# Move the low half of the gated output's bf16 split (z_lo, ZS, YF, zl_ready) from GpSimd to the vector engine

A Trainium2 kernel in raw Bass, reviewed for correctness before it was run.

## The reference

~~~python
import numpy as np
import jax
import jax.numpy as jnp
def _softmax(x, axis=-1):
    return jax.nn.softmax(x, axis=axis)
def _gelu(x):
    return jax.nn.gelu(x, approximate=True)
def _silu(x):
    return jax.nn.silu(x)
def _sigmoid(x):
    return jax.nn.sigmoid(x)
def _layernorm(x, axis=-1, eps=1e-05):
    m = jnp.mean(x, axis=axis, keepdims=True)
    v = jnp.var(x, axis=axis, keepdims=True)
    return (x - m) / jnp.sqrt(v + eps)
def _scatter_add(tgt, idx, src, axis=0):
    return tgt.at[idx].add(src)
def _segment_sum(src, seg, n):
    return jax.ops.segment_sum(src, seg, n)
kernel_name = 'mk_macaron_d1_jaxref_r8_d34b66'
def setup_inputs(seed: int=0):
    np.random.seed(seed)
    _w = jnp.asarray
    def _L0_attn_setup():
        import jax, jax.numpy as jnp
        import numpy as np
        from jax import lax
        H, KVH, D, CHUNK = (32, 8, 128, 128)
        ROPE_THETA = 10000.0
        RMS_EPS = 1e-05
        def _rope_tables(L):
            inv_freq = 1.0 / ROPE_THETA ** (jnp.arange(0, D, 2, dtype=jnp.float32) / D)
            ang = jnp.arange(L, dtype=jnp.float32)[:, None] * inv_freq
            cos = jnp.concatenate([jnp.cos(ang), jnp.cos(ang)], axis=-1)[:, None, :]
            sin = jnp.concatenate([jnp.sin(ang), jnp.sin(ang)], axis=-1)[:, None, :]
            return (cos, sin)
        def _apply_rope(x, cos, sin):
            half = D // 2
            rot = jnp.concatenate([-x[..., half:], x[..., :half]], axis=-1)
            return x * cos + rot * sin
        key = jax.random.key(seed)
        ks = jax.random.split(key, 10)
        B, L, HID = (1, 512, 512)
        s = lambda fan: 1.0 / np.sqrt(fan)
        return {'hidden_states': jax.random.normal(ks[0], (B, L, HID), jnp.float32), 'Wq': jax.random.normal(ks[1], (H * D, HID), jnp.float32) * s(HID), 'Wk': jax.random.normal(ks[2], (KVH * D, HID), jnp.float32) * s(HID), 'Wv': jax.random.normal(ks[3], (KVH * D, HID), jnp.float32) * s(HID), 'Wo': jax.random.normal(ks[4], (HID, H * D), jnp.float32) * s(H * D), 'Wg': jax.random.normal(ks[5], (H * D, HID), jnp.float32) * (s(HID) * 2 ** (-2.5)), 'Win': jax.random.normal(ks[6], (H, HID), jnp.float32) * s(HID), 'dt_bias': jnp.zeros((H,), jnp.float32), 'A_log_bias': jnp.log(jax.random.uniform(ks[7], (H,), jnp.float32, 1.0, 16.0)), 'gnorm_w': jnp.ones((D,), jnp.float32)}
    _L0_attn_in = _L0_attn_setup()
    def _L0_ffn_setup():
        import jax, jax.numpy as jnp
        import numpy as np
        K_TOP = 8
        key = jax.random.key(seed)
        k1, k2, k3 = jax.random.split(key, 3)
        B, S, H, E = (4, 512, 512, 64)
        hidden_states = jax.random.normal(k1, (B, S, H), dtype=jnp.float32)
        router_weight = jax.random.normal(k2, (E, H), dtype=jnp.float32)
        router_bias = jnp.zeros((E,), dtype=jnp.float32)
        expert_bias = jax.random.normal(k3, (E, H), dtype=jnp.float32) * 0.1
        return {'hidden_states': hidden_states, 'router_weight': router_weight, 'router_bias': router_bias, 'expert_bias': expert_bias}
    _L0_ffn_in = _L0_ffn_setup()
    _d = {'L0_attn_hidden_states': _L0_attn_in['hidden_states'], 'L0_attn_Wq': _L0_attn_in['Wq'], 'L0_attn_Wk': _L0_attn_in['Wk'], 'L0_attn_Wv': _L0_attn_in['Wv'], 'L0_attn_Wo': _L0_attn_in['Wo'], 'L0_attn_Wg': _L0_attn_in['Wg'], 'L0_attn_Win': _L0_attn_in['Win'], 'L0_attn_dt_bias': _L0_attn_in['dt_bias'], 'L0_attn_A_log_bias': _L0_attn_in['A_log_bias'], 'L0_attn_gnorm_w': _L0_attn_in['gnorm_w'], 'L0_ffn_router_weight': _L0_ffn_in['router_weight'], 'L0_ffn_router_bias': _L0_ffn_in['router_bias'], 'L0_ffn_expert_bias': _L0_ffn_in['expert_bias']}
    _x0 = _d['L0_attn_hidden_states']
    _d['L0_attn_hidden_states'] = jax.random.normal(jax.random.fold_in(jax.random.key(seed), 1), (1, 2048, 512), dtype=_x0.dtype)
    del _x0
    return _d
def reference(L0_attn_hidden_states, L0_attn_Wq, L0_attn_Wk, L0_attn_Wv, L0_attn_Wo, L0_attn_Wg, L0_attn_Win, L0_attn_dt_bias, L0_attn_A_log_bias, L0_attn_gnorm_w, L0_ffn_router_weight, L0_ffn_router_bias, L0_ffn_expert_bias):
    def _L0_attn_ref(hidden_states, Wq, Wk, Wv, Wo, Wg, Win, dt_bias, A_log_bias, gnorm_w):
        import jax, jax.numpy as jnp
        import numpy as np
        from jax import lax
        H, KVH, D, CHUNK = (32, 8, 128, 128)
        ROPE_THETA = 10000.0
        RMS_EPS = 1e-05
        def _rope_tables(L):
            inv_freq = 1.0 / ROPE_THETA ** (jnp.arange(0, D, 2, dtype=jnp.float32) / D)
            ang = jnp.arange(L, dtype=jnp.float32)[:, None] * inv_freq
            cos = jnp.concatenate([jnp.cos(ang), jnp.cos(ang)], axis=-1)[:, None, :]
            sin = jnp.concatenate([jnp.sin(ang), jnp.sin(ang)], axis=-1)[:, None, :]
            return (cos, sin)
        def _apply_rope(x, cos, sin):
            half = D // 2
            rot = jnp.concatenate([-x[..., half:], x[..., :half]], axis=-1)
            return x * cos + rot * sin
        B, L, HID = hidden_states.shape
        NC = L // CHUNK
        q = (hidden_states @ Wq.T).reshape(B, L, H, D)
        k = (hidden_states @ Wk.T).reshape(B, L, KVH, D)
        v = (hidden_states @ Wv.T).reshape(B, L, KVH, D)
        cos, sin = _rope_tables(L)
        q = _apply_rope(q, cos, sin)
        k = _apply_rope(k, cos, sin)
        k = jnp.repeat(k, H // KVH, axis=2)
        v = jnp.repeat(v, H // KVH, axis=2)
        dt = jax.nn.softplus(hidden_states @ Win.T + dt_bias)
        A = -jnp.exp(A_log_bias)
        g = dt * A
        def chunked(t):
            return t.transpose(0, 2, 1, 3).reshape(B, H, NC, CHUNK, D)
        qc, kc = (chunked(q), chunked(k))
        xc = chunked(v * dt[..., None])
        gc = g.transpose(0, 2, 1).reshape(B, H, NC, CHUNK)
        G = jnp.cumsum(gc, axis=-1)
        scores = jnp.einsum('bhnid,bhnjd->bhnij', qc, kc)
        idx = jnp.arange(CHUNK)
        causal = idx[:, None] >= idx[None, :]
        decay = jnp.where(causal, jnp.exp(G[..., :, None] - G[..., None, :]), 0.0)
        y_intra = jnp.einsum('bhnij,bhnjd->bhnid', scores * decay, xc)
        Glast = G[..., -1:]
        k_dec = kc * jnp.exp(Glast - G)[..., None]
        cstates = jnp.einsum('bhnjd,bhnje->bhnde', k_dec, xc)
        chunk_decay = jnp.exp(G[..., -1])
        def step(state, inp):
            dec, cs = inp
            return (state * dec + cs, state)
        init = jnp.zeros((B, H, D, D), hidden_states.dtype)
        _, prev = lax.scan(step, init, (chunk_decay.transpose(2, 0, 1)[..., None, None], cstates.transpose(2, 0, 1, 3, 4)))
        prev = prev.transpose(1, 2, 0, 3, 4)
        y_inter = jnp.einsum('bhnid,bhnde->bhnie', qc * jnp.exp(G)[..., None], prev)
        y = (y_intra + y_inter).reshape(B, H, L, D).transpose(0, 2, 1, 3)
        rms = jnp.sqrt(jnp.mean(jnp.square(y), axis=-1, keepdims=True) + RMS_EPS)
        y = y / rms * gnorm_w
        gate = (hidden_states @ Wg.T).reshape(B, L, H, D)
        y = y * (gate * jax.nn.sigmoid(gate))
        return y.reshape(B, L, H * D) @ Wo.T
    def _L0_ffn_ref(hidden_states, router_weight, router_bias, expert_bias):
        import jax, jax.numpy as jnp
        import numpy as np
        K_TOP = 8
        B, S, H = hidden_states.shape
        E = router_weight.shape[0]
        T = B * S
        flat = hidden_states.reshape(T, H)
        logits = jnp.einsum('th,eh->te', flat, router_weight) + router_bias
        scores = jax.nn.softmax(logits, axis=-1)
        topk_w, topk_idx = jax.lax.top_k(scores, K_TOP)
        w_sum = topk_w.sum(axis=-1, keepdims=True)
        w_dense = jnp.zeros((T, E), dtype=scores.dtype).at[jnp.arange(T)[:, None], topk_idx].add(topk_w)
        bias_mix = jnp.einsum('te,eh->th', w_dense, expert_bias)
        out = flat * w_sum + bias_mix
        return out.reshape(B, S, H)
    x = L0_attn_hidden_states
    x = x + 0.5 * _L0_ffn_ref(_layernorm(x, axis=-1), L0_ffn_router_weight, L0_ffn_router_bias, L0_ffn_expert_bias)
    x = x + _L0_attn_ref(_layernorm(x, axis=-1), L0_attn_Wq, L0_attn_Wk, L0_attn_Wv, L0_attn_Wo, L0_attn_Wg, L0_attn_Win, L0_attn_dt_bias, L0_attn_A_log_bias, L0_attn_gnorm_w)
    x = x + 0.5 * _L0_ffn_ref(_layernorm(x, axis=-1), L0_ffn_router_weight, L0_ffn_router_bias, L0_ffn_expert_bias)
    return x
_drawn_inputs = setup_inputs
def setup_inputs(seed=0):
    import zlib
    import numpy as np
    out = dict(_drawn_inputs(seed))
    spreads = {'L0_attn_dt_bias': (0.0, 0.8),
     'L0_attn_gnorm_w': (1.0, 0.6),
     'L0_ffn_router_bias': (0.0, 0.8)}
    factors = {'L0_attn_Win': 2.755, 'L0_attn_A_log_bias': 3.496}
    for name, (base, spread) in spreads.items():
        noise = np.random.default_rng([zlib.crc32(name.encode()), seed]).standard_normal(out[name].shape)
        drawn = base * np.exp(spread * noise) if base else spread * noise
        out[name] = jnp.asarray(drawn.astype(out[name].dtype))
    for name, factor in factors.items():
        out[name] = (out[name] * factor).astype(out[name].dtype)
    return out
~~~

## The kernel before

This version passed the check below.

Parts that the change does not touch are left out, as marked.

~~~python
from collections import namedtuple
from contextlib import ExitStack
import numpy as np
import concourse.bass as bass
from concourse import mybir
F32 = mybir.dt.float32
BF16 = mybir.dt.bfloat16
ALU = mybir.AluOpType
ACT = mybir.ActivationFunctionType
AX = mybir.AxisListType
P = 128
HID = 512
KT = HID // P
H, KVH = 32, 8
G = H // KVH
L = 2048
NCH = L // P
BLK = 4
TB = BLK * P
NB = L // TB
NE = 64
TOPK = 8
EPS = 1e-5
FAR = 1.0e30
GW = G * P
NPIECE = 2 + 3 * G
PK, PQ, PV_, PG, PO = 0, 1, 1 + G, 2 + G, 2 + 2 * G
NFILL = 2 + 2 * G
PEEL = 3
FILLS = {0: {"A": 0, "B": 1, "C": 2}, 1: {"A": 3, "B": 4, "C": 5}, 2: {"A": 6, "B": 7}, 3: {"A": 8, "B": 9}}
EARLY_BANK = (1, 7, 1, 7, 1, 7, 0, 1, 0, 1)
EARLY_AFTER = {2: 0, 3: 1, 4: 2, 5: 3, 7: 4, 8: 6, 9: 7}
T_PARTS = (("turn", 0, 0, 4), ("turn", 1, 0, 4), ("turn", 2, 0, 4), ("second", 0, 0, 4), ("turn", 3, 0, 2), ("dt", 0, 0, 1), ("turn", 3, 2,
           2), ("second", 1, 0, 4), ("dt", 1, 0, 1), ("second", 2, 0, 4), ("dt", 2, 0, 1), ("second", 3, 0, 4), ("dt", 3, 0, 1))
T_ORDER = [(kind, f, first + i) for kind, f, first, count in T_PARTS for i in range(count)]
T_BANK = (2, 3, 6)
HI = {9: (0, 1), 10: (2, 3), 11: (4, 5), 12: (6, 7), 13: (8, 9), 17: (10, 11), 18: (12, 13)}
GATES_STEP = 13
LO_POOL = {n: HI[n][:1] for n in HI if n < NCH}
LO_DVE = {n: HI[n][1:] if n < NCH else HI[n] for n in HI}
SUMS_STEP = {4: 2, 6: 3}
SEND_STEP = {5: 2, 7: 3}
LOADS = {3: (0, 1), 9: (2, 3), 10: (4, 5), 11: (6, 7), 12: (8, 9), 13: (10, 11), 17: (12, 13)}
POOL_LO = [i for n in sorted(LO_POOL) for i in LO_POOL[n]]
DVE_LO = [i for n in sorted(LO_DVE) for i in LO_DVE[n]]
# ... lines 46 to 58 left out
def build(nc, x, cos, sin, masks, wall, rwt, rb, eb2, wint, dtb, alog, gn, out):
    rows_dram = nc.dram_tensor("rows_dram", (NCH, KVH, GW), F32).ap()
    with ExitStack() as ctx:
        def sb(name, shape, dt=F32):
            return ctx.enter_context(nc.sbuf_tensor(name, shape, dt))
        class Sem:
            def __init__(self, name, per=0, before=0, free=0):
                self.sem = ctx.enter_context(nc.semaphore(name))
# ... lines 67 to 70 left out
        ACC = sb("ACC", [P, NCH, HID])
        def memory(stack, tensors):
            return [stack.enter_context(nc.sbuf_tensor(name, shape, dt)) for name, shape, dt in tensors]
        def expert_memory(stack, e):
            XT, LG, MX, W = memory(stack, ((e + "XT", [P, 2, BLK, HID], F32), (e + "LG", [P, BLK, NE], F32), (e + "MX", [P, BLK, TOPK], F32),
# ... lines 76 to 80 left out
        with ExitStack() as over:
            FINAL = expert_memory(over, "T")
        XTH = sb("XTH", [P, KT, L], BF16)
        XTL = sb("XTL", [P, KT, L], BF16)
        COS = sb("COS", [P, L])
        SIN = sb("SIN", [P, L])
        WH = sb("WH", [P, NPIECE, HID], BF16)
        WL = sb("WL", [P, NPIECE, HID], BF16)
        STAGE = sb("STAGE", [P, 2, HID])
        EG = sb("EG", [P, NCH * H])
        WJ = sb("WJ", [P, NCH * H])
        DT = sb("DT", [P, NCH * H])
        DCH = sb("DCH", [P, NCH * H])
        NG = sb("NG", [P, NCH * H])
        ROWS = sb("ROWS", [P, 2, GW])
        AFTER = sb("AFTER", [P, P])
        IDF = sb("IDF", [P, P])
        IDB = sb("IDB", [P, P], BF16)
        HALF = sb("HALF", [P, G])
        EPSC = sb("EPSC", [P, G])
        GNH = sb("GNH", [P, 1])
        RWT = sb("RWT", [P, KT, NE])
        RB = sb("RB", [P, NE])
        CONST = sb("CONST", [P, 4 * P])
        BS = sb("BS", [P, 2, 2, BLK, 6])
        MV = sb("MV", [P, 2, 2, BLK, 2])
        VE = sb("VE", [P, 2, 2, BLK])
        RSTD = sb("RSTD", [P, 2, 2, BLK])
        NMR = sb("NMR", [P, 2, 2, BLK])
        DTB = sb("DTB", [P, H])
        ALOG = sb("ALOG", [P, H])
        BANK = [ctx.enter_context(nc.psum_tensor(f"B{i}", [P, 512], F32)) for i in range(8)]
        RING = (BANK[1], BANK[3], BANK[0])
        B_S, B_PV, B_IN, B_CS, B_OUT = BANK[2], *BANK[4:8]
# ... lines 115 to 134 left out
        with ExitStack() as over:
            FIRST = expert_memory(over, "F")
            WINF, WINH, WINL, GN, XN = memory(over, (
                ("WINF", [P, KT, H], F32), ("WINH", [P, KT, H], BF16), ("WINL", [P, KT, H], BF16),
                ("GN", [P, 1], F32), ("XN", [P, BLK, HID], F32)))
        PF = sb("PF", [P, GW])
        PH = sb("PH", [P, GW], BF16)
        PL = sb("PL", [P, GW], BF16)
        ZS = sb("ZS", [P, 2, GW], BF16)
        WVF = sb("WVF", [P, G, P])
        WVH = sb("WVH", [P, GW], BF16)
        WVL = sb("WVL", [P, GW], BF16)
        YF = sb("YF", [P, GW])
        SS = sb("SS", [P, G])
        RM = sb("RM", [P, G])
        RR = sb("RR", [P, G])
        ZT = sb("ZT", [P, 2, 2, GW], BF16)
        ST = sb("ST", [P, GW])
        STH = sb("STH", [P, GW], BF16)
        STL = sb("STL", [P, GW], BF16)
# ... lines 155 to 157 left out
        QH, QL = two("QH", [P, G, TB], BF16), two("QL", [P, G, TB], BF16)
        K2, KD2 = two("K2", [P, 2, TB], BF16), two("KD2", [P, 2, TB], BF16)
        VF, VH, VL = two("VF", [P, TB]), two("VH", [P, TB], BF16), two("VL", [P, TB], BF16)
        QS = sb("QS", [P, 2, TB])
        QF = sb("QF", [P, G, TB])
# ... lines 163 to 167 left out
        KF = sb("KF", [P, TB])
        EARLY = [W[:, i:i + 2, :].rearrange("p i n -> p (i n)").bitcast(F32) for W in (WH, WL) for i in (PO, PO + 2)]
        LTF, TRIF, ONES, NGT = (CONST[:, i * P:(i + 1) * P] for i in range(4))
# ... lines 171 to 253 left out
        def _(sp):
# ... lines 255 to 270 left out
            def load_piece(g, i, before):
                if g or i >= 6:
                    signal, k = wl_of(((i - 2) if g or i >= 8 else i - 6) % NPIECE)
                    sp.wait_ge(signal.sem, signal.at(before if i < 2 else g, k))
                sp.dma_start(STAGE[:, i % 2, :], wall[g, i] if isinstance(g, int)
                             else wall[bass.ds(g, 1), i].rearrange("a p n -> (a p) n")).then_inc(w_landed[i % 2].sem, 16)
# ... lines 277 to 294 left out
            def turn_z(g, n):
                sp.wait_ge(zl_ready.sem, zl_ready.at(g, n))
                sp.wait_ge(out_full.sem, out_full.at(g, n - 2))
                sp.dma_start_transpose(ZT[:, n % 2, :, :].rearrange("p a (h t) -> p (a h) t", h=G),
                                       ZS[:, :, :].rearrange("p a e -> p (a e)")).then_inc(z_turned.sem, 16)
            def turn_keys(g, b):
                sp.wait_ge(ql_ready.sem, ql_ready.at(g, 3 * b))
                sp.wait_ge(cs_full.sem, cs_full.at(g, cs_event(4 * (b - 1) - 1)))
                sp.dma_start_transpose(KD2[b % 2][:, :, :].rearrange("p a (s d) -> p (a s) d", d=P),
# ... lines 304 to 345 left out
        def dve_stats(dve, w, f, chunks=range(BLK)):
# ... lines 347 to 350 left out
            A = chunks_of(f)
            for i in chunks:
# ... lines 353 to 356 left out
                if f >= NB:
                    dve.wait_ge(out_free.sem, out_free.at(KVH - 1, (f - NB) * BLK + i))
                nc.vector.bn_stats(BS[:, w, f % 2, i, :], A[:, i, :]).then_inc(f_bs[w].sem, 1)
            if BLK - 1 not in chunks:
# ... lines 361 to 397 left out
        def pe_turn(pe, f, chunks=range(BLK)):
            A = chunks_of(f)
            for i in chunks:
# ... lines 401 to 404 left out
                else:
                    pe.wait_ge(out_free.sem, out_free.at(KVH - 1, (f - NB) * BLK + i))
                if f < NB:
                    t_free(pe, "turn", f, i)
                elif f == NB and i:
                    pe.wait_ge(f_xnt.sem, f_xnt.at(NB, i - 1))
                elif f == NB + 1 and i < 2:
                    pe.wait_ge(st_ready.sem, st_ready.at(KVH - 1, cs_event(NCH - 2)))
                elif f > NB:
                    pe.wait_ge(f_xnt.sem, f_xnt.at(f, i - 2))
# ... lines 415 to 425 left out
        def pe_logits(pe, f, chunks=range(BLK)):
# ... lines 427 to 432 left out
            elif f == NB + 1:
                pe.wait_ge(out_free.sem, out_free.at(KVH - 1, NCH - BLK - 1))
            else:
                pe.wait_ge(f_wtc.sem, f_wtc.at(f - 2, 0))
# ... lines 437 to 464 left out
        def dve_weigh(dve, f):
# ... lines 466 to 479 left out
            dve.wait_ge(f_hi.sem, f_hi.at(f, 0))
            nc.vector.tensor_tensor(e.WHL[:, :, NE:2 * NE], e.WU[:, :, :], e.WHL[:, :, 0:NE], ALU.subtract).then_inc(f_lo.sem, 1)
        def act_exp(act, f):
            e = expert(f)
# ... lines 484 to 488 left out
        def pe_weights(pe, f):
# ... lines 490 to 492 left out
            WTP = logits(f)[:, 0:256].bitcast(BF16)
# ... lines 494 to 500 left out
        def pe_mix(pe, f, chunks=range(BLK)):
# ... lines 502 to 504 left out
            if f == NB:
                pe.wait_ge(lows_ready.sem, 3)
                pe.wait_ge(inter_read.sem, inter_read.at(KVH - 1, in_event(NCH - 1)))
                pe.wait_ge(z_ready.sem, z_ready.at(KVH - 1, NCH - 1))
            for i in chunks:
                if f == NB and i >= 2:
                    pe.wait_ge(out_free.sem, out_free.at(KVH - 1, (NCH - 2, NCH - 3)[i - 2]))
                elif f == NB + 1 and i == BLK - 1:
                    pe.wait_ge(out_free.sem, out_free.at(KVH - 1, NCH - 1))
                elif f > NB + 1 and i >= 2:
                    pe.wait_ge(f_part.sem, 2 * (f - NB - 2) + i - 1)
# ... lines 516 to 547 left out
        def pool_added(pool, f, chunks):
            A = chunks_of(f)
# ... lines 550 to 568 left out
        def act_normalise(act, f, chunks=range(BLK)):
            act.wait_ge(f_nmr[1].sem, f_nmr[1].at(f, 0))
            A = chunks_of(f)
# ... lines 572 to 588 left out
        def dve_turned2(dve, f, chunks=range(BLK)):
            for i in chunks:
                dve.wait_ge(f_xth.sem, f_xth.at(f, i))
                tok = f * TB + i * P
                nc.vector.tensor_tensor(XTL[:, :, tok:tok + P], t_bank("second", f, i)[:, :].rearrange("p (k t) -> p k t", k=KT),
                                        XTH[:, :, tok:tok + P], ALU.subtract).then_inc(f_xtl.sem, 1)
        def pe_dt(pe, f):
            t_free(pe, "dt", f, 0)
# ... lines 597 to 605 left out
        BH = BLK * H
# ... lines 607 to 623 left out
        def dve_series(dve, q, part):
            X, E, R, S, Y = (pair(T, q) for T in (DT, EG, WJ, DCH, NG))
# ... lines 626 to 680 left out
        def _(pe):
# ... lines 682 to 691 left out
            def fill(g, b, item, n, fresh, gw):
# ... lines 693 to 696 left out
                if fresh:
                    piece = item if item <= PV_ else PG + KT - 1
                    pe.wait_ge(wh_ready.sem, wh_ready.at(gw, piece))
                    if item <= PV_:
                        signal, k = wl_of(piece)
                        pe.wait_ge(signal.sem, signal.at(gw, k))
                if item < PV_:
                    for k in range(KT):
# ... lines 705 to 713 left out
                else:
                    t = t0 + (item - PG) * P
                    if fresh and item == PG:
# ... lines 717 to 719 left out
                        for k in range(KT):
                            signal, i = wl_of(PG + k)
                            pe.wait_ge(signal.sem, signal.at(gw, i))
                            ins = nc.tensor.matmul(into[:, :], XTH[:, k, t:t + P], WL[:, PG + k, :], start=False, stop=k == KT - 1)
                        ins.then_inc(ring_full.sem, 1)
# ... lines 725 to 729 left out
            def scores(g, n):
                b, s = divmod(n, BLK)
                par, t = b % 2, s * P
                if s == 0:
                    pe.wait_ge(qh_ready.sem, qh_ready.at(g, 5 * b + 4))
                    pe.wait_ge(ql_ready.sem, ql_ready.at(g, 3 * b + 2))
                    pe.wait_ge(ql2_ready.sem, ql2_ready.at(g, 2 * b + 1))
                pe.wait_ge(p_ready.sem, p_ready.at(g, n - 1))
                mm3(B_S[:, :], K2[par][:, 0, t:t + P], K2[par][:, 1, t:t + P], QH[par][:, :, t:t + P], QL[par][:, :, t:t + P],
                        True, True).then_inc(scores_full.sem, 1)
            def read_state(g, n):
                b, s = divmod(n, BLK)
                par, t = b % 2, s * P
                if n % NCH:
                    pe.wait_ge(inter_read.sem, inter_read.at(g, in_event(n - 1)))
                    pe.wait_ge(sth_ready.sem, sth_ready.at(g, cs_event(n - 1)))
                    pe.wait_ge(stl_ready.sem, stl_ready.at(g, cs_event(n - 1)))
                    for h in range(G):
                        c = slice(h * P, (h + 1) * P)
                        ins = mm3(B_IN[:, c], QH[par][:, h, t:t + P], QL[par][:, h, t:t + P], STH[:, c], STL[:, c], True, True)
                    ins.then_inc(inter_full.sem, 1)
            def attend(g, n):
                b, s = divmod(n, BLK)
                par, t = b % 2, s * P
                pe.wait_ge(z_ready.sem, z_ready.at(g, n - 1))
                pe.wait_ge(ph_ready.sem, ph_ready.at(g, n))
                pe.wait_ge(pl_ready.sem, pl_ready.at(g, n))
                if s == 0:
                    pe.wait_ge(v_ready.sem, v_ready.at(g, b))
# ... lines 759 to 763 left out
                if n % NCH == NCH - 1:
                    return
                pe.wait_ge(st_ready.sem, st_ready.at(g, cs_event(n - 1)))
                pe.wait_ge(wvh_ready.sem, wvh_ready.at(g, cs_event(n)))
                pe.wait_ge(wvl_ready.sem, wvl_ready.at(g, cs_event(n)))
                if s == 0:
                    pe.wait_ge(keys_turned.sem, 16 * keys_turned.at(g, b))
                mm3(B_CS[:, :], KD2[par][:, 0, t:t + P], KD2[par][:, 1, t:t + P], WVH[:, :], WVL[:, :], True, True).then_inc(cs_full.sem, 1)
            def project_out(g, n, last=False):
                into = out_bank(n, last)
                if last and n >= NCH - BLK:
                    pe.wait_ge(ring_free.sem, ring_free.at(g, use_of(NB - 1, NFILL - 1)))
                    pe.wait_ge(out_free.sem, out_free.at(g, n - 2))
                else:
                    pe.wait_ge(out_free.sem, out_free.at(g, n - 1))
                pe.wait_ge(z_turned.sem, 16 * z_turned.at(g, n))
                if n % NCH == 0:
# ... lines 781 to 785 left out
                    for h in range(G):
                        c = slice(h * P, (h + 1) * P)
                        signal, k = wl_of(PO + h)
                        pe.wait_ge(signal.sem, signal.at(g, n // NCH * signal.per + k))
                        ins = nc.tensor.matmul(into[:, :], ZT[:, n % 2, 0, c], WL[:, PO + h, :], start=False, stop=h == G - 1)
                    ins.then_inc(out_full.sem, 1)
# ... lines 792 to 873 left out
            def step(g, n, last):
# ... lines 875 to 883 left out
                if g == 0 and n in SUMS_STEP:
                    pe.wait_ge(out_free.sem, out_free.at(0, n - 3))
                    pe_sums(pe, SUMS_STEP[n])
                read_state(g, n)
# ... lines 888 to 902 left out
                if last and n == NCH - 4:
                    pe.wait_ge(out_free.sem, out_free.at(g, 2 * BLK + 1))
                    pe_turn(pe, NB, (0,))
                if last and n == NCH - 3:
# ... lines 907 to 935 left out
        def _(act):
# ... lines 937 to 951 left out
            def swap(g, b, j, use):
                sl = (j + 1) % 2
                act.wait_ge(ring_full.sem, ring_full.at(g, use))
                act.wait_ge(qf_ready.sem, qf_ready.at(g, 5 * b + j - (2 if j else 1)))
                nc.scalar.activation(QS[0:64, sl, :], bank(g, use)[64:128, :], ACT.Copy)
                nc.scalar.activation(QS[64:128, sl, :], bank(g, use)[0:64, :], ACT.Copy).then_inc(swap_ready.sem, 1)
            def hi(g, b, j):
                act.wait_ge(qf_ready.sem, qf_ready.at(g, 5 * b + j))
                act.wait_ge(inter_full.sem, inter_full.at(g, in_event(4 * (b - 1) - 1)))
                if j:
# ... lines 962 to 965 left out
            def values(g, b, use):
                act.wait_ge(ring_full.sem, ring_full.at(g, use))
                act.wait_ge(intra_full.sem, intra_full.at(g, 4 * (b - 1) - 1))
                act.wait_ge(wvf_ready.sem, wvf_ready.at(g, cs_event(4 * (b - 1) - 1)))
                nc.scalar.activation(VF[b % 2][:, :], bank(g, use)[:, :], ACT.Copy)
                nc.scalar.activation(VH[b % 2][:, :], bank(g, use)[:, :], ACT.Copy).then_inc(v_ready.sem, 1)
            def gate_slot(b, s):
                return G2[:, s + b % 2 * (s == BLK - 1), :]
            def gate(g, b, s, use):
                act.wait_ge(ring_full.sem, ring_full.at(g, use))
                act.wait_ge(z_ready.sem, z_ready.at(g, 4 * (b - (2 if s == BLK - 1 else 1)) + s))
                nc.scalar.activation(gate_slot(b, s), bank(g, use)[:, :], ACT.Tanh, scale=0.5).then_inc(tanh_ready.sem, 1)
            def decay(g, n):
                act.wait_ge(rows_masked.sem, rows_masked.at(g, n))
                act.wait_ge(ph_ready.sem, ph_ready.at(g, n - 1))
                act.wait_ge(pl_ready.sem, pl_ready.at(g, n - 1))
                for h in range(G):
                    c = slice(h * P, (h + 1) * P)
                    ins = nc.scalar.activation(PF[:, c], ROWS[:, n % 2, c], ACT.Exp, bias=tab(NG, g, n)[:, h:h + 1], scale=-1.0)
                ins.then_inc(decay_ready.sem, 1)
            def p_hi(g, n):
                act.wait_ge(p_ready.sem, p_ready.at(g, n))
                act.wait_ge(intra_full.sem, intra_full.at(g, n - 1))
                nc.scalar.activation(PH[:, :], PF[:, :], ACT.Copy).then_inc(ph_ready.sem, 1)
            def wv_hi(g, n):
                if n % NCH == NCH - 1:
                    return
                act.wait_ge(wvf_ready.sem, wvf_ready.at(g, cs_event(n)))
                act.wait_ge(cs_full.sem, cs_full.at(g, cs_event(n - 1)))
                nc.scalar.activation(WVH[:, :], WVF[:, :, :].rearrange("p h e -> p (h e)"), ACT.Copy).then_inc(wvh_ready.sem, 1)
            def state_hi(g, n):
                if n % NCH == NCH - 1:
                    return
                act.wait_ge(st_ready.sem, st_ready.at(g, cs_event(n)))
                act.wait_ge(inter_full.sem, inter_full.at(g, in_event(n)))
                nc.scalar.activation(STH[:, :], ST[:, :], ACT.Copy).then_inc(sth_ready.sem, 1)
            def square(g, n):
                if n % NCH:
                    act.wait_ge(y_ready.sem, y_ready.at(g, in_event(n)))
                else:
                    act.wait_ge(intra_full.sem, intra_full.at(g, n))
                    act.wait_ge(zl_ready.sem, zl_ready.at(g, n - 1))
                act.wait_ge(rm_ready.sem, rm_ready.at(g, n - 1))
                for h in range(G):
                    ins = nc.scalar.activation(YF[:, h * P:(h + 1) * P], B_PV[:, h * P:(h + 1) * P], ACT.Square,
                                               scale=float(P) ** -0.5, accum_out=SS[:, h:h + 1])
                ins.then_inc(ss_ready.sem, 1)
            def z_hi(g, n):
                act.wait_ge(z_ready.sem, z_ready.at(g, n))
                if n or g:
                    act.wait_ge(z_turned.sem, 16 * z_turned.at(g, n - 1))
                nc.scalar.activation(ZS[:, 0, :], YF[:, :], ACT.Copy).then_inc(zh_ready.sem, 1)
            def both(i):
                split_hi(0, i)
# ... lines 1020 to 1201 left out
        def _(pool):
            def split_lo(g, i):
                pool.wait_ge(wh_ready.sem, wh_ready.at(g, i))
                nc.gpsimd.tensor_tensor(WL[:, i, :], EARLY[i - 2] if g == 0 and 2 <= i < 6 else STAGE[:, i % 2, :], WH[:, i, :],
                                        ALU.subtract).then_inc(wl_of(i)[0].sem, 1)
            def times_sin(g, b, j):
                sl = (j + 1) % 2
# ... lines 1209 to 1211 left out
            def lo(g, b, j):
# ... lines 1213 to 1215 left out
                else:
                    ins = nc.gpsimd.tensor_tensor(K2[b % 2][:, 1, :], KF[:, :], K2[b % 2][:, 0, :], ALU.subtract)
                ins.then_inc(ql_ready.sem, 1)
            def mask_rows(g, n):
                pool.wait_ge(rows_landed[n % 2].sem, g * (NCH // 2 * 16) + (n // 2 + 1) * 16)
                rows = ROWS[:, n % 2, :].rearrange("p (h i) -> p h i", h=G)
                nc.gpsimd.tensor_tensor(rows, rows, AFTER[:, None, :].broadcast_to([P, G, P]), ALU.add).then_inc(rows_masked.sem, 1)
            def weighted_v(g, n):
# ... lines 1224 to 1226 left out
                pool.wait_ge(wvh_ready.sem, wvh_ready.at(g, cs_event(n - 1)))
                pool.wait_ge(wvl_ready.sem, wvl_ready.at(g, cs_event(n - 1)))
                if s == 0:
                    pool.wait_ge(v_ready.sem, v_ready.at(g, b))
                nc.gpsimd.tensor_tensor(WVF[:, :, :], VF[b % 2][:, None, s * P:(s + 1) * P].broadcast_to([P, G, P]),
                                            tab(WJ, g, n)[:, :, None].broadcast_to([P, G, P]), ALU.mult).then_inc(wvf_ready.sem, 1)
            def wv_lo(g, n):
                if n % NCH == NCH - 1:
                    return
                pool.wait_ge(wvh_ready.sem, wvh_ready.at(g, cs_event(n)))
                pool.wait_ge(cs_full.sem, cs_full.at(g, cs_event(n - 1)))
                nc.gpsimd.tensor_tensor(WVL[:, :], WVF[:, :, :].rearrange("p h e -> p (h e)"), WVH[:, :], ALU.subtract).then_inc(wvl_ready.sem, 1)
            def p_lo(g, n):
                pool.wait_ge(ph_ready.sem, ph_ready.at(g, n))
                nc.gpsimd.tensor_tensor(PL[:, :], PF[:, :], PH[:, :], ALU.subtract).then_inc(pl_ready.sem, 1)
            def z_lo(g, n):
                pool.wait_ge(zh_ready.sem, zh_ready.at(g, n))
                nc.gpsimd.tensor_tensor(ZS[:, 1, :], YF[:, :], ZS[:, 0, :], ALU.subtract).then_inc(zl_ready.sem, 1)
            def inv_rms(g, n):
                pool.wait_ge(ss_ready.sem, ss_ready.at(g, n))
                nc.gpsimd.tensor_tensor(RM[:, :], SS[:, :], EPSC[:, :], ALU.add).then_inc(rm_ready.sem, 1)
                pool.wait_ge(rm_ready.sem, rm_ready.at(g, n))
                pool.wait_ge(z_ready.sem, z_ready.at(g, n - 1))
                nc.gpsimd.tensor_tensor(RR[:, :], RM[:, :], HALF[:, :], ALU.pow).then_inc(rr_ready.sem, 1)
            def both(i):
                split_lo(0, i)
                split_lo(0, i + 1)
            for signal in (pl_ready, ql_ready, wvf_ready, wvl_ready, rm_ready, zl_ready):
                pool.sem_inc(signal.sem, signal.free)
            nc.gpsimd.memset(WH[:, PO - 1, :], 0.0).then_inc(zero_ready.sem, 1)
            nc.gpsimd.memset(ONES, 1.0).then_inc(ones_ready.sem, 1)
            nc.gpsimd.memset(HALF[:, :], -0.5).then_inc(const_pool.sem, 1)
            nc.gpsimd.memset(EPSC[:, :], EPS).then_inc(const_pool.sem, 1)
            pool.wait_ge(const_pool.sem, 2)
            pool_rstd(pool, 0, 0)
            pool.wait_ge(const_act.sem, 2)
            nc.gpsimd.tensor_tensor(FIRST.EBL[:, :], FIRST.EBF[:, :], FIRST.EBH[:, :], ALU.subtract).then_inc(lows_ready.sem, 1)
            pool_scales(pool, 0)
            nc.gpsimd.tensor_tensor(WINL[:, :, :], WINF[:, :, :], WINH[:, :, :], ALU.subtract).then_inc(lows_ready.sem, 1)
            pool_residual(pool, 0)
            split_lo(0, 1)
# ... lines 1268 to 1306 left out
            weighted_v(0, 0)
            p_lo(0, 0)
            wv_lo(0, 0)
            def step(g, n, last):
                b, s = divmod(n, BLK)
                now = filled(n, last)
                nxt = not (last and n == NCH - 1)
                def sine(x):
                    times_sin(g, b + 1, now[x])
                def next_lo():
                    for i in weights_at(LO_POOL, n, last):
                        split_lo(g + 1 if n >= PEEL else g, i)
                if n:
                    z_lo(g, n - 1)
                if g == 0 and n in SEND_STEP:
                    pool_wj(pool, SEND_STEP[n])
                if nxt:
                    if g == 0 and n in (7, 11):
                        pool.wait_ge(d_wj.sem, d_wj.at((n + 1) // BLK, 0))
                    weighted_v(g, n + 1)
                if s == 1 and now:
                    lo(g, b + 1, FILLS[0]["A"])
                if s == 2 and now:
                    lo(g, b + 1, FILLS[1]["A"])
                    lo(g, b + 1, FILLS[1]["B"])
                if s < 2 and now:
# ... lines 1333 to 1356 left out
                    pool_rstd(pool, 0, NB)
                if last and n == NCH - 2:
                    pool_rstd(pool, 0, NB + 1)
                    pool.wait_ge(const_act.sem, 3)
                    nc.gpsimd.tensor_tensor(FINAL.EBL[:, :], FINAL.EBF[:, :], FINAL.EBH[:, :], ALU.subtract).then_inc(lows_ready.sem, 1)
            for n in range(PEEL):
                step(0, n, False)
            for g in range(KVH - 1):
                for n in steps(False):
                    step(g, n, False)
            for n in steps(True):
                step(KVH - 1, n, True)
            z_lo(KVH - 1, NCH - 1)
            pool_scales(pool, NB)
            pool_residual(pool, NB)
            pool_rstd(pool, 0, NB + 2)
            pool_scales(pool, NB + 1)
            pool_residual(pool, NB + 1)
            pool_rstd(pool, 0, NB + 3)
            pool_scales(pool, NB + 2)
            pool_residual(pool, NB + 2)
            pool_added(pool, NB + 1, (2,))
            pool_scales(pool, NB + 3)
            pool_added(pool, NB + 1, (3,))
            pool_added(pool, NB + 2, (2, 3))
        @block.vector
        def _(dve):
            def rotated(j):
                return QF[:, j - 1, :] if j else KF[:, :]
            def times_cos(g, b, j, use):
# ... lines 1387 to 1389 left out
                if j in (1, 2):
                    dve.wait_ge(ql2_ready.sem, ql2_ready.at(g, 2 * (b - 1) + j - 1))
                else:
                    dve.wait_ge(ql_ready.sem, ql_ready.at(g, 3 * (b - 1) + max(j - 2, 0)))
                nc.vector.tensor_tensor(rotated(j), bank(g, use)[:, :], COS[:, t0:t0 + TB], ALU.mult).then_inc(ring_free.sem, 1)
            def add_sin(g, b, j, use):
                dve.wait_ge(ring_free.sem, ring_free.at(g, use))
                dve.wait_ge(sin_ready.sem, sin_ready.at(g, 5 * b + j))
                nc.vector.tensor_tensor(rotated(j), rotated(j), QS[:, (j + 1) % 2, :], ALU.add).then_inc(qf_ready.sem, 1)
            def q_lo(g, b, j):
                dve.wait_ge(qh_ready.sem, qh_ready.at(g, 5 * b + j))
                nc.vector.tensor_tensor(QL[b % 2][:, j - 1, :], QF[:, j - 1, :], QH[b % 2][:, j - 1, :],
                                        ALU.subtract).then_inc(ql2_ready.sem, 1)
            def v_lo(g, b, use):
                dve.wait_ge(v_ready.sem, v_ready.at(g, b))
                dve.wait_ge(intra_full.sem, intra_full.at(g, 4 * (b - 1) - 1))
                nc.vector.tensor_tensor(VL[b % 2][:, :], bank(g, use)[:, :], VH[b % 2][:, :], ALU.subtract).then_inc(ring_free.sem, 1)
            def silu2(g, b, s, use):
                dve.wait_ge(tanh_ready.sem, tanh_ready.at(g, 4 * b + s))
                slot = G2[:, s + b % 2 * (s == BLK - 1), :]
                nc.vector.scalar_tensor_tensor(slot, slot, 1.0, bank(g, use)[:, :], ALU.add, ALU.mult).then_inc(ring_free.sem, 1)
            def decayed(g, n):
                dve.wait_ge(scores_full.sem, scores_full.at(g, n))
                dve.wait_ge(decay_ready.sem, decay_ready.at(g, n))
                dt = tab(DT, g, n)
                for h in range(G):
                    c = slice(h * P, (h + 1) * P)
                    ins = nc.vector.scalar_tensor_tensor(PF[:, c], B_S[:, c], dt[:, h:h + 1], PF[:, c], ALU.mult, ALU.mult)
                ins.then_inc(p_ready.sem, 1)
            def scale_inter(g, n):
                if n % NCH == 0:
                    return
                dve.wait_ge(inter_full.sem, inter_full.at(g, in_event(n)))
                dve.wait_ge(zl_ready.sem, zl_ready.at(g, n - 1))
                nc.vector.tensor_tensor(YF[:, :].rearrange("p (h e) -> p h e", h=G), B_IN[:, :].rearrange("p (h e) -> p h e", h=G),
                                            tab(EG, g, n)[:, :, None].broadcast_to([P, G, P]), ALU.mult).then_inc(inter_read.sem, 1)
            def combine(g, n):
                if n % NCH == 0:
                    return
                dve.wait_ge(inter_read.sem, inter_read.at(g, in_event(n)))
                dve.wait_ge(intra_full.sem, intra_full.at(g, n))
                nc.vector.tensor_tensor(B_PV[:, :], B_PV[:, :], YF[:, :], ALU.add).then_inc(y_ready.sem, 1)
            def update_state(g, n):
                if n % NCH == NCH - 1:
                    return
                dve.wait_ge(cs_full.sem, cs_full.at(g, cs_event(n)))
                dve.wait_ge(sth_ready.sem, sth_ready.at(g, cs_event(n - 1)))
                dve.wait_ge(stl_ready.sem, stl_ready.at(g, cs_event(n - 1)))
                if n % NCH == 0:
                    nc.vector.tensor_copy(ST[:, :], B_CS[:, :]).then_inc(st_ready.sem, 1)
                    return
                dc = tab(DCH, g, n)
                for h in range(G):
                    c = slice(h * P, (h + 1) * P)
                    ins = nc.vector.scalar_tensor_tensor(ST[:, c], ST[:, c], dc[:, h:h + 1], B_CS[:, c], ALU.mult, ALU.add)
                ins.then_inc(st_ready.sem, 1)
            def state_lo(g, n):
                if n % NCH == NCH - 1:
                    return
                dve.wait_ge(sth_ready.sem, sth_ready.at(g, cs_event(n)))
                dve.wait_ge(inter_full.sem, inter_full.at(g, in_event(n)))
                nc.vector.tensor_tensor(STL[:, :], ST[:, :], STH[:, :], ALU.subtract).then_inc(stl_ready.sem, 1)
            def gated(g, n):
                b, s = divmod(n, BLK)
                dve.wait_ge(rr_ready.sem, rr_ready.at(g, n))
                if n % NCH == 0:
                    dve.wait_ge(zl_ready.sem, zl_ready.at(g, n - 1))
                if s == 0:
                    dve.wait_ge(ring_free.sem, ring_free.at(g, use_of(b, NFILL - 1)))
                for h in range(G):
                    c = slice(h * P, (h + 1) * P)
                    ins = nc.vector.scalar_tensor_tensor(YF[:, c], B_PV[:, c], RR[:, h:h + 1], G2[:, s + b % 2 * (s == BLK - 1), c],
                                                         ALU.mult, ALU.mult)
                ins.then_inc(z_ready.sem, 1)
            def w_lo(g, i):
                dve.wait_ge(wh_ready.sem, wh_ready.at(g, i))
                if i >= PO:
                    ins = nc.vector.scalar_tensor_tensor(WL[:, i, :], STAGE[:, i % 2, :], GNH[:, 0:1], WH[:, i, :], ALU.mult, ALU.subtract)
                else:
                    ins = nc.vector.tensor_tensor(WL[:, i, :], STAGE[:, i % 2, :], WH[:, i, :], ALU.subtract)
                ins.then_inc(wl_dve.sem, 1)
            def add_out(g, n, last=False):
                dve.wait_ge(out_full.sem, out_full.at(g, n))
                nc.vector.tensor_tensor(ACC[:, n % NCH, :], ACC[:, n % NCH, :], out_bank(n, last)[:, :], ALU.add).then_inc(out_free.sem, 1)
            def gates(k):
                dve_logits(dve, k)
                dve_choose(dve, k)
                dve_weigh(dve, k)
            for signal in (ql2_ready, p_ready, qf_ready, out_free, z_ready, inter_read, st_ready, stl_ready):
                dve.sem_inc(signal.sem, signal.free)
            dve.wait_ge(id_landed.sem, 16)
            nc.vector.tensor_copy(IDB[:, :], IDF[:, :]).then_inc(idb_ready.sem, 1)
            dve_stats(dve, 0, 0, (0, 1))
            dve_centre(dve)
            dve_stats(dve, 0, 0, (2, 3))
            dve_logits(dve, 0)
            dve_choose(dve, 0)
            dve_stats(dve, 0, 1, (0,))
            dve_weigh(dve, 0)
            dve_stats(dve, 0, 1, (1, 2, 3))
            dve_mixed(dve, 0, (0, 1))
# ... lines 1491 to 1565 left out
            def step(g, n, last):
# ... lines 1567 to 1571 left out
                def slot(x):
                    if now[x] < PV_:
                        times_cos(g, b + 1, now[x], use(now[x]))
                    else:
                        silu2(g, b + 1, now[x] - PG, use(now[x]))
                def next_lo():
                    for i in weights_at(LO_DVE, n, last):
                        w_lo(g + 1 if n >= PEEL else g, i)
                def add(item):
                    add_sin(g, b + 1, item, use(item))
                if nxt:
                    decayed(g, n + 1)
                if g == 0 and n == 0:
                    dve_series(dve, 1, 1)
                if s == 1 and now:
                    add(FILLS[0]["C"])
                if s == 2 and now:
                    v_lo(g, b + 1, use(PV_))
                    add(FILLS[1]["B"])
                if s != 2 and n >= PEEL:
                    add_out(g, n - 3, last)
                if s == 1 and now:
                    q_lo(g, b + 1, FILLS[0]["B"])
                scale_inter(g, n)
                if now:
# ... lines 1597 to 1622 left out
                    slot("C")
                if n % NCH not in (2, GATES_STEP):
                    next_lo()
                if g == 0 and n in (1, 2):
                    dve_series(dve, 1, n + 1)
            for n in range(PEEL):
                step(0, n, False)
            for g in range(KVH - 1):
                for n in steps(False):
                    step(g, n, False)
            for n in steps(True):
                step(KVH - 1, n, True)
            dve_choose(dve, NB)
            dve_weigh(dve, NB)
            add_out(KVH - 1, NCH - 2, True)
            dve_mixed(dve, NB)
            dve_stats(dve, 0, NB + 2)
            dve_logits(dve, NB + 1)
            dve_choose(dve, NB + 1)
            dve_weigh(dve, NB + 1)
            add_out(KVH - 1, NCH - 1, True)
            dve_stats(dve, 0, NB + 3)
            dve_logits(dve, NB + 2)
            dve_choose(dve, NB + 2)
            dve_weigh(dve, NB + 2)
# ... lines 1648 to 1662 left out
def kernel(**inputs):
# ... lines 1664 to 1687 left out
    aps = [nc.dram_tensor(k, v.shape, mybir.dt.from_np(v.dtype), kind="ExternalInput").ap() for k, v in arrays.items()]
    o = nc.dram_tensor("out", (NB, P, BLK, HID), F32, kind="ExternalOutput").ap()
# ... lines 1690 to 1693 left out
~~~

## The change

The residual half of the split of the gated rows, `ZS[:, 1, :] = YF - ZS[:, 0, :]`, moves from the GpSimd queue to the vector queue. It is issued once per chunk, right after `decayed(g, n + 1)`, and once after the last step. The starting credit of `zl_ready` moves to the vector engine with it. The vector engine's own waits on `zl_ready` in `scale_inter` and `gated` go, because producer and waiter now share one in-order queue, and GpSimd is relieved of one 512-column subtraction per chunk.

~~~diff
--- before.py
+++ after.py
@@ -1238,11 +1238,8 @@
                 nc.gpsimd.tensor_tensor(WVL[:, :], WVF[:, :, :].rearrange("p h e -> p (h e)"), WVH[:, :], ALU.subtract).then_inc(wvl_ready.sem, 1)
             def p_lo(g, n):
                 pool.wait_ge(ph_ready.sem, ph_ready.at(g, n))
                 nc.gpsimd.tensor_tensor(PL[:, :], PF[:, :], PH[:, :], ALU.subtract).then_inc(pl_ready.sem, 1)
-            def z_lo(g, n):
-                pool.wait_ge(zh_ready.sem, zh_ready.at(g, n))
-                nc.gpsimd.tensor_tensor(ZS[:, 1, :], YF[:, :], ZS[:, 0, :], ALU.subtract).then_inc(zl_ready.sem, 1)
             def inv_rms(g, n):
                 pool.wait_ge(ss_ready.sem, ss_ready.at(g, n))
                 nc.gpsimd.tensor_tensor(RM[:, :], SS[:, :], EPSC[:, :], ALU.add).then_inc(rm_ready.sem, 1)
                 pool.wait_ge(rm_ready.sem, rm_ready.at(g, n))
@@ -1250,9 +1247,9 @@
                 nc.gpsimd.tensor_tensor(RR[:, :], RM[:, :], HALF[:, :], ALU.pow).then_inc(rr_ready.sem, 1)
             def both(i):
                 split_lo(0, i)
                 split_lo(0, i + 1)
-            for signal in (pl_ready, ql_ready, wvf_ready, wvl_ready, rm_ready, zl_ready):
+            for signal in (pl_ready, ql_ready, wvf_ready, wvl_ready, rm_ready):
                 pool.sem_inc(signal.sem, signal.free)
             nc.gpsimd.memset(WH[:, PO - 1, :], 0.0).then_inc(zero_ready.sem, 1)
             nc.gpsimd.memset(ONES, 1.0).then_inc(ones_ready.sem, 1)
             nc.gpsimd.memset(HALF[:, :], -0.5).then_inc(const_pool.sem, 1)
@@ -1315,10 +1312,8 @@
                     times_sin(g, b + 1, now[x])
                 def next_lo():
                     for i in weights_at(LO_POOL, n, last):
                         split_lo(g + 1 if n >= PEEL else g, i)
-                if n:
-                    z_lo(g, n - 1)
                 if g == 0 and n in SEND_STEP:
                     pool_wj(pool, SEND_STEP[n])
                 if nxt:
                     if g == 0 and n in (7, 11):
@@ -1365,9 +1360,8 @@
                 for n in steps(False):
                     step(g, n, False)
             for n in steps(True):
                 step(KVH - 1, n, True)
-            z_lo(KVH - 1, NCH - 1)
             pool_scales(pool, NB)
             pool_residual(pool, NB)
             pool_rstd(pool, 0, NB + 2)
             pool_scales(pool, NB + 1)
@@ -1419,9 +1413,8 @@
             def scale_inter(g, n):
                 if n % NCH == 0:
                     return
                 dve.wait_ge(inter_full.sem, inter_full.at(g, in_event(n)))
-                dve.wait_ge(zl_ready.sem, zl_ready.at(g, n - 1))
                 nc.vector.tensor_tensor(YF[:, :].rearrange("p (h e) -> p h e", h=G), B_IN[:, :].rearrange("p (h e) -> p h e", h=G),
                                             tab(EG, g, n)[:, :, None].broadcast_to([P, G, P]), ALU.mult).then_inc(inter_read.sem, 1)
             def combine(g, n):
                 if n % NCH == 0:
@@ -1451,10 +1444,8 @@
                 nc.vector.tensor_tensor(STL[:, :], ST[:, :], STH[:, :], ALU.subtract).then_inc(stl_ready.sem, 1)
             def gated(g, n):
                 b, s = divmod(n, BLK)
                 dve.wait_ge(rr_ready.sem, rr_ready.at(g, n))
-                if n % NCH == 0:
-                    dve.wait_ge(zl_ready.sem, zl_ready.at(g, n - 1))
                 if s == 0:
                     dve.wait_ge(ring_free.sem, ring_free.at(g, use_of(b, NFILL - 1)))
                 for h in range(G):
                     c = slice(h * P, (h + 1) * P)
@@ -1467,16 +1458,19 @@
                     ins = nc.vector.scalar_tensor_tensor(WL[:, i, :], STAGE[:, i % 2, :], GNH[:, 0:1], WH[:, i, :], ALU.mult, ALU.subtract)
                 else:
                     ins = nc.vector.tensor_tensor(WL[:, i, :], STAGE[:, i % 2, :], WH[:, i, :], ALU.subtract)
                 ins.then_inc(wl_dve.sem, 1)
+            def z_lo(g, n):
+                dve.wait_ge(zh_ready.sem, zh_ready.at(g, n))
+                nc.vector.tensor_tensor(ZS[:, 1, :], YF[:, :], ZS[:, 0, :], ALU.subtract).then_inc(zl_ready.sem, 1)
             def add_out(g, n, last=False):
                 dve.wait_ge(out_full.sem, out_full.at(g, n))
                 nc.vector.tensor_tensor(ACC[:, n % NCH, :], ACC[:, n % NCH, :], out_bank(n, last)[:, :], ALU.add).then_inc(out_free.sem, 1)
             def gates(k):
                 dve_logits(dve, k)
                 dve_choose(dve, k)
                 dve_weigh(dve, k)
-            for signal in (ql2_ready, p_ready, qf_ready, out_free, z_ready, inter_read, st_ready, stl_ready):
+            for signal in (ql2_ready, p_ready, qf_ready, out_free, z_ready, inter_read, st_ready, stl_ready, zl_ready):
                 dve.sem_inc(signal.sem, signal.free)
             dve.wait_ge(id_landed.sem, 16)
             nc.vector.tensor_copy(IDB[:, :], IDF[:, :]).then_inc(idb_ready.sem, 1)
             dve_stats(dve, 0, 0, (0, 1))
@@ -1580,8 +1574,10 @@
                 def add(item):
                     add_sin(g, b + 1, item, use(item))
                 if nxt:
                     decayed(g, n + 1)
+                if n:
+                    z_lo(g, n - 1)
                 if g == 0 and n == 0:
                     dve_series(dve, 1, 1)
                 if s == 1 and now:
                     add(FILLS[0]["C"])
@@ -1631,8 +1627,9 @@
                 for n in steps(False):
                     step(g, n, False)
             for n in steps(True):
                 step(KVH - 1, n, True)
+            z_lo(KVH - 1, NCH - 1)
             dve_choose(dve, NB)
             dve_weigh(dve, NB)
             add_out(KVH - 1, NCH - 2, True)
             dve_mixed(dve, NB)
~~~

## The check

The check is the build for the chip, then a run in the instruction-level simulator with its race detector on. The run must end, and the outputs must be finite and agree with the reference within bounds. The ways it can end:

A. it passes
B. a data race: two accesses to the same memory (SBUF, PSUM or DRAM) that nothing orders, a PSUM bank conflict among them
C. a semaphore race: a wait that different increments can meet, or an increment or clear that is not ordered with a wait and can change what the wait sees
D. deadlock or hang: instructions wait on each other for ever, whether the build finds the cycle, the simulator stops, or the run times out
E. NaN or inf turns up in an output or on the way
F. wrong values: finite, but they differ from the reference by more than the check allows
G. a read of memory that was never written or still holds another tile's data, or an access out of bounds
H. the build refuses the kernel: no space, an operand or instruction that the hardware rules do not allow, or a check of the builder such as low-precision accumulation
I. the chip stops the program with an error

## The review, before the run

**Counts of `zl_ready`.** Before, GpSimd gave the credit and one increment per chunk. Now `dve.sem_inc(signal.sem, signal.free)` gives the credit, and `z_lo(g, n - 1)` under `if n:` plus the trailing `z_lo(KVH - 1, NCH - 1)` give the increments. The peel and loop structure is the same on both engines, so each chunk still gets exactly one. No second engine increments it. The remaining waits, in `square` and `turn_z`, keep their values.

**ZS.** `z_lo` waits `zh_ready.at(g, n)`, and `z_hi` itself waits `z_turned` of the previous chunk. The overwrite of `ZS[:, 1, :]` therefore follows the transpose that read it. The next `z_hi` also waits `z_turned`, and `turn_z` waits `zl_ready`, so `ZS[:, 0, :]` is not replaced under the new reader. Safe.

**YF, read by z_lo.** `gated` writes YF and raises `z_ready`, `z_hi` waits for it, and `z_lo` waits `zh_ready`. This read-after-write on the vector engine goes through semaphores. Safe.

**YF, overwritten by square on ScalarE.** For `n % NCH == 0`, `square` waits `zl_ready.at(g, n - 1)`. Otherwise it waits `y_ready`, posted by a later vector instruction than `z_lo`. The kernel already relies on in-order completion by putting `then_inc` on only the last of four instructions. Safe.

**YF, overwritten by gated at a group's first chunk.** The removed wait was redundant. `square` waits `zl_ready`, then `ss_ready`, `rm_ready` and `rr_ready` lead to `gated`. Safe.

**YF, overwritten by scale_inter.** This is the place that deserves the least trust. In step n the vector queue now holds `z_lo(n-1)`, which reads all 512 columns of YF, and then `scale_inter(n)`, which writes the same columns. The line `dve.wait_ge(zl_ready.sem, zl_ready.at(g, n - 1))` is gone.

What remains is `inter_full.at(g, in_event(n))`. It comes from `read_state(n)`, which waits `inter_read(n-1)`, `sth_ready(n-1)` and `stl_ready(n-1)`. The vector-engine posts among these should belong to step n-1, ahead of `z_lo(n-1)`. Only `g == 0` with n = 4 or 6 has a visible later link, through `out_free.at(0, n - 3)` before `read_state`. At s == 2, `add_out` does not even precede `scale_inter`.

For most chunks, then, only program order on one engine separates the read from the write. Intervening instructions such as `add_sin`, `v_lo` or `add_out` post nothing that `scale_inter` waits for.

The old code never visibly relies on program order for this kind of pair. `update_state` waits `stl_ready`, which the vector engine raises itself, before overwriting ST. `times_cos` waits `ql2_ready`, also its own, before overwriting QF. `weighted_v` on GpSimd waits `wvl_ready`, and `decay` on ScalarE waits `ph_ready`. `gated` waits `ring_free` for a much earlier `silu2` result. That pattern fits a detector that accepts only a completed semaphore between two instructions of one engine. The Trainium skill (DVE Perf Modes) measures only same-engine read-after-write as unsafe. A detector that exempts write-after-read would let this pass, and a chip would probably compute the right values.

**Deadlock.** `z_lo(n-1)` now stands ahead of this step's `add_sin`, `q_lo` and `add_out`. If ScalarE issues `z_hi(n-1)` after a `hi` that needs this step's `qf_ready`, the queues block. ScalarE's step order is not shown. GpSimd formerly did `z_lo` first in its step, which suggests `z_hi` is early. The placement after `decayed` also leaves `p_hi(n+1)` free. The tail call before `dve_choose(dve, NB)` has the same modest risk.

**Operands and numerics.** Both SBUF inputs start at partition 0. Shapes and the bf16 output are unchanged, as is the subtraction. No PSUM bank, allocation or initialisation changes.

Chances: A 34%, B 51%, C 2%, D 9%, E 1%, F 1%, G 1%, H 1%, I 0%.

Forecast: B

## The result

The version failed with a data race.

~~~text
RaceCondition: Single-core race (core 0)
WRITE(YF) without proper synchronization with prior op READ(YF) which is DVE instruction #248, but this WRITE is only synchronized with DVE instructions through #243.
Prior Instruction I-23160 : DVE TensorTensor wait:S[zh_ready]>=1 out=[dt.bfloat16@ZS_set+512:[[1024, 128], [1, 512]]] in=[dt.float32@YF_set:[[512, 128], [1, 512]], dt.bfloat16@ZS_set:[[1024, 128], [1, 512]]] op=AluOpType.subtract  update:S[zl_ready]++1
Current Instruction I-23167 : DVE TensorTensor wait:S[inter_full]>=6 out=[dt.float32@YF_set:[[512, 128], [1, 512]]] in=[dt.float32@B5_set:[[512, 128], [1, 512]], dt.float32@EG_set+32:[[512, 128], [1, 4], [0, 128]]] op=AluOpType.mult  update:S[inter_read]++1
~~~

## The repair

A later version passed the same check. Against the failing version:

~~~diff
--- before.py
+++ after.py
@@ -1408,18 +1408,19 @@
                 dt = tab(DT, g, n)
                 for h in range(G):
                     c = slice(h * P, (h + 1) * P)
                     ins = nc.vector.scalar_tensor_tensor(PF[:, c], B_S[:, c], dt[:, h:h + 1], PF[:, c], ALU.mult, ALU.mult)
                 ins.then_inc(p_ready.sem, 1)
             def scale_inter(g, n):
                 if n % NCH == 0:
                     return
                 dve.wait_ge(inter_full.sem, inter_full.at(g, in_event(n)))
+                dve.wait_ge(zl_ready.sem, zl_ready.at(g, n - 1))
                 nc.vector.tensor_tensor(YF[:, :].rearrange("p (h e) -> p h e", h=G), B_IN[:, :].rearrange("p (h e) -> p h e", h=G),
                                             tab(EG, g, n)[:, :, None].broadcast_to([P, G, P]), ALU.mult).then_inc(inter_read.sem, 1)
             def combine(g, n):
                 if n % NCH == 0:
                     return
                 dve.wait_ge(inter_read.sem, inter_read.at(g, in_event(n)))
                 dve.wait_ge(intra_full.sem, intra_full.at(g, n))
                 nc.vector.tensor_tensor(B_PV[:, :], B_PV[:, :], YF[:, :], ALU.add).then_inc(y_ready.sem, 1)
             def update_state(g, n):
@@ -1439,18 +1440,20 @@
             def state_lo(g, n):
                 if n % NCH == NCH - 1:
                     return
                 dve.wait_ge(sth_ready.sem, sth_ready.at(g, cs_event(n)))
                 dve.wait_ge(inter_full.sem, inter_full.at(g, in_event(n)))
                 nc.vector.tensor_tensor(STL[:, :], ST[:, :], STH[:, :], ALU.subtract).then_inc(stl_ready.sem, 1)
             def gated(g, n):
                 b, s = divmod(n, BLK)
                 dve.wait_ge(rr_ready.sem, rr_ready.at(g, n))
+                if n % NCH == 0:
+                    dve.wait_ge(zl_ready.sem, zl_ready.at(g, n - 1))
                 if s == 0:
                     dve.wait_ge(ring_free.sem, ring_free.at(g, use_of(b, NFILL - 1)))
                 for h in range(G):
                     c = slice(h * P, (h + 1) * P)
                     ins = nc.vector.scalar_tensor_tensor(YF[:, c], B_PV[:, c], RR[:, h:h + 1], G2[:, s + b % 2 * (s == BLK - 1), c],
                                                          ALU.mult, ALU.mult)
                 ins.then_inc(z_ready.sem, 1)
             def w_lo(g, i):
                 dve.wait_ge(wh_ready.sem, wh_ready.at(g, i))
~~~

## Which parts matter

Each of these was run through the same check:

- only the part of the repair at lines 1417 to 1417 (from `nc.vector.tensor_tensor(YF[:, :].rearrange("p (h e) -> p h e", h=G), B`) of the failing version: passed the check
- only the part of the repair at lines 1448 to 1448 (from `if s == 0:`) of the failing version: failed with a data race, as before

## Why

**The fault.** The change moves `z_lo` to the vector queue and drops `dve.wait_ge(zl_ready.sem, zl_ready.at(g, n - 1))` from `scale_inter`. The premise is that one in-order queue already orders the two. In the vector engine's step, `z_lo(g, n - 1)` comes after `decayed(g, n + 1)` and before `scale_inter(g, n)`. The first reads all 512 columns of YF and the second overwrites them.

**What the tool names.** The prior instruction has `op=AluOpType.subtract`, reads YF, writes `ZS_set+512` and updates `zl_ready`. That is `z_lo`. The current instruction has `wait:S[inter_full]>=6`, multiplies B5 by EG into YF and updates `inter_read`. That is `scale_inter`, since B5 is `B_IN`. The read is DVE instruction #248, and the write is ordered only after DVE instructions up to #243.

**Why the order stops short.** The only wait left in `scale_inter` is `inter_full`. It is raised by `read_state(g, n)`, which waits `inter_read`, `sth_ready` and `stl_ready` for chunk n-1. The vector posts behind that chain are `scale_inter`, `update_state` and `state_lo` of chunk n-1. By the shown calls the first precedes `z_lo(g, n - 1)`; the calls of the other two are left out, and the tool's #243 fits their coming earlier too. Nothing in the lines shown waits on `zl_ready` for chunk n-1 on the way. The detector therefore finds a write-after-read pair on one engine with no completed semaphore between them.

The gap from #243 to #248 would fit the four instructions of `decayed` standing directly ahead of `z_lo`. The message does not say what #244 to #247 are. The chunk is not counted out either, because `tab` and the `at` arithmetic are left out.

**What the repair does.** It restores two waits. The one in `scale_inter`, inserted before the line at 1417, passed the check alone. `z_lo` increments `zl_ready` when it completes, so waiting for that value puts the write after the end of the read. This is a real ordering and not a way of hiding the report. The wait should seldom cost much, because `z_lo` is issued earlier in the same queue; no timing was shown.

The wait restored in `gated`, before the line at 1448, has nothing to do with the failure. Applied alone it failed as before, and the other part passed without it. The code agrees. For `n % NCH == 0`, `square` already waits `zl_ready.at(g, n - 1)`, and `ss_ready`, `rm_ready` and `rr_ready` carry that order to `gated`.

The move itself, the credit of `zl_ready`, its counts and the position of `z_lo` are untouched by the repair, and a version with all of them passed.

**Not settled.** The tool reports one pair, and whether other trips would be reported in the failing version is not shown. By the lines shown, most other chunks have the same shape.

## On a chip

Harm on a chip is not shown and seems unlikely: both instructions sit in VectorE's in-order queue, and the later one only overwrites what the earlier one reads. The Trainium skill (VectorE: DVE Perf Modes) says that a next op normally waits for the pipeline to drain but can start earlier when it is not held, and the stale data it measured between two instructions of one engine came from reads after writes, not this write after read. A chip run of this kernel is not shown.

## The review in hindsight

The review was right in letter and place. It singled out `scale_inter` as deserving least trust, quoted the removed wait, and followed `inter_full` back to vector posts of step n-1 that come before `z_lo(n-1)`. That fits the tool's "only synchronized with DVE instructions through #243".

The deciding step was reading the kernel's own habits: `update_state` waits `stl_ready` and `times_cos` waits `ql2_ready`, both raised by the vector engine itself, before overwriting what an earlier vector instruction read. It also judged the `gated` wait redundant, and the run of parts bears that out.

One small flaw does not affect the result. It counts n = 6 as having a later link through `out_free.at(0, n - 3)`, then says that at s == 2 `add_out` does not precede `scale_inter`. Chunk 6 has s == 2, so the two remarks do not fit together: no `add_out` stands between `z_lo` and `scale_inter` there, so n = 6 has no later link.

## What to carry to other kernels

When an operation moves onto the engine of an instruction that waited for it, do not drop the waits between them merely because both now share a queue. In this run the race detector did not accept program order alone between two vector instructions, even for a write after a read. For each wait removed, follow the remaining waits back and check whether they reach an increment by the moved instruction or by a later compute instruction or drain on its engine; a wait may prove redundant because another chain covers it, as the one in `gated` did here. Existing waits of an engine on its own semaphores are a sign that the kernel depends on such waits.
